# A change to a kernel

A Trainium2 kernel in Tile. Each change is traced through the code before it is run; then its result is given, and at the end why.

## The inputs

From the reference program:

~~~python
kernel_name = 'mk_seq_preln_d1_jaxref_r4_85541d'
_drawn_inputs = setup_inputs
def setup_inputs(seed: int=0):
    np.random.seed(seed)
    _w = jnp.asarray
    def _L0_attn_setup():
        import jax, jax.numpy as jnp
        import numpy as np
        B, T, D, H = (64, 128, 256, 256)
        key = jax.random.key(seed)
        k1, k2, k3 = jax.random.split(key, 3)
        scale = 0.02
        return {'x': jax.random.normal(k1, (B, T, D), dtype=jnp.float32), 'Wi': jax.random.normal(k2, (H, D), dtype=jnp.float32) * scale, 'bi': jnp.zeros((H,), dtype=jnp.float32), 'Wh': jax.random.normal(k3, (H, H), dtype=jnp.float32) * scale, 'bh': jnp.zeros((H,), dtype=jnp.float32)}
    _L0_attn_in = _L0_attn_setup()
    def _L0_ffn_setup():
        import jax, jax.numpy as jnp
        import numpy as np
        B, T, D = (4, 512, 256)
        H, DH, E, SEL = (8, 64, 5, 2)
        def _topk_mask(logits, k):
            _, idx = jax.lax.top_k(logits, k)
            return jnp.sum(jax.nn.one_hot(idx, logits.shape[-1], dtype=logits.dtype), axis=-2)
        key = jax.random.key(seed)
        ks = jax.random.split(key, 7)
        s = 0.02
        x = jax.random.normal(ks[0], (B, T, D), dtype=jnp.float32)
        Wq = jax.random.normal(ks[1], (D, H * DH), dtype=jnp.float32) * s
        Wk = jax.random.normal(ks[2], (D, H * DH), dtype=jnp.float32) * s
        Ws = jax.random.normal(ks[3], (D, H * E), dtype=jnp.float32) * s
        Wd = jax.random.normal(ks[4], (D, H * E), dtype=jnp.float32) * s
        Wv = jax.random.normal(ks[5], (E, D, DH), dtype=jnp.float32) * s
        Wo = jax.random.normal(ks[6], (E, DH, D), dtype=jnp.float32) * s
        return {'x': x, 'Wq': Wq, 'Wk': Wk, 'Ws': Ws, 'Wd': Wd, 'Wv': Wv, 'Wo': Wo}
    _L0_ffn_in = _L0_ffn_setup()
    _d = {'L0_attn_x': _L0_attn_in['x'], 'L0_attn_Wi': _L0_attn_in['Wi'], 'L0_attn_bi': _L0_attn_in['bi'], 'L0_attn_Wh': _L0_attn_in['Wh'], 'L0_attn_bh': _L0_attn_in['bh'], 'L0_ffn_Wq': _L0_ffn_in['Wq'], 'L0_ffn_Wk': _L0_ffn_in['Wk'], 'L0_ffn_Ws': _L0_ffn_in['Ws'], 'L0_ffn_Wd': _L0_ffn_in['Wd'], 'L0_ffn_Wv': _L0_ffn_in['Wv'], 'L0_ffn_Wo': _L0_ffn_in['Wo']}
    _x0 = _d['L0_attn_x']
    _d['L0_attn_x'] = jax.random.normal(jax.random.fold_in(jax.random.key(seed), 1), (2, 2048, 256), dtype=_x0.dtype)
    del _x0
    return _d
def setup_inputs(seed=0):
    import zlib
    import numpy as np
    out = dict(_drawn_inputs(seed))
    spreads = {'L0_attn_bi': (0.0, 0.1), 'L0_attn_bh': (0.0, 0.1)}
    factors = {'L0_ffn_Wq': 8.0,
     'L0_ffn_Wk': 8.0,
     'L0_ffn_Ws': 7.448,
     'L0_ffn_Wd': 5.795,
     'L0_ffn_Wv': 2.752,
     'L0_ffn_Wo': 2.773}
    for name, (base, spread) in spreads.items():
        noise = np.random.default_rng([zlib.crc32(name.encode()), seed]).standard_normal(out[name].shape)
        drawn = base * np.exp(spread * noise) if base else spread * noise
        out[name] = jnp.asarray(drawn.astype(out[name].dtype))
    for name, factor in factors.items():
        out[name] = (out[name] * factor).astype(out[name].dtype)
    return out
~~~

## The kernel

This version passes the check below.

~~~python
from contextlib import ExitStack
import concourse.bass as bass
import concourse.tile as tile
from concourse import mybir
from concourse.masks import make_identity
from concourse._compat import with_exitstack
F32 = mybir.dt.float32
I32 = mybir.dt.int32
AF = mybir.ActivationFunctionType
ALU = mybir.AluOpType
AX = mybir.AxisListType
P = 128
EPS = 1e-5
PSUM = bass.MemoryType.PSUM
@with_exitstack
def rnn_then_switchhead_kernel(
    ctx: ExitStack,
    tc: tile.TileContext,
    x: bass.AP,
    WiT: bass.AP,
    bi: bass.AP,
    WhT: bass.AP,
    bh: bass.AP,
    Wq: bass.AP,
    Wk: bass.AP,
    Ws: bass.AP,
    Wd: bass.AP,
    Wv: bass.AP,
    Wo: bass.AP,
    out: bass.AP,
):
    nc = tc.nc
    B, T, D = x.shape
    E, _, DH = Wv.shape
    H = Wq.shape[1] // DH
    KC = D // P
    NCH = T // P
    NP = H // 2
    QB = 512
    NQ = T // QB
    QS = QB // P
    ED = E * DH
    HE = H * E
    SCALE = float(DH) ** -0.5
    const = ctx.enter_context(tc.tile_pool(name="const", bufs=1))
    keep = ctx.enter_context(tc.tile_pool(name="keep", bufs=1))
    rw = ctx.enter_context(ExitStack())
    rconst = rw.enter_context(tc.tile_pool(name="rconst", bufs=1))
    xt = []
    for c in range(NCH):
        t = rconst.tile([P, B, D], F32, tag=f"x{c}", name=f"x{c}")
        xt.append(t)
    dram = ctx.enter_context(tc.tile_pool(name="dram", bufs=1, space=bass.MemoryType.DRAM))
    x1d = dram.tile([NCH, P, B, D], F32, name="x1d")
    xvd = dram.tile([B, NCH // 4, P, 4, DH, E], F32, name="xvd")
    def load_x(c):
        nc.sync.dma_start(
            out=xt[c], in_=x.rearrange("b (n s) d -> s n b d", s=NCH)[c]
        )
    load_x(0)
    wi = rconst.tile([P, KC, D], F32, name="wi")
    wh = rconst.tile([P, KC, D], F32, name="wh")
    bias = rconst.tile([P, 2, KC], F32, name="bias")
    bsum = rconst.tile([P, KC], F32, name="bsum")
    nc.scalar.dma_start(out=wi, in_=WiT.rearrange("(c p) h -> p c h", p=P))
    nc.scalar.dma_start(out=wh, in_=WhT.rearrange("(c p) h -> p c h", p=P))
    with nc.allow_non_contiguous_dma(reason="two columns of biases"):
        nc.scalar.dma_start(out=bias[:, 0, :], in_=bi.rearrange("(c p) -> p c", p=P))
        nc.scalar.dma_start(out=bias[:, 1, :], in_=bh.rearrange("(c p) -> p c", p=P))
    nc.vector.tensor_tensor(bsum, bias[:, 0, :], bias[:, 1, :], ALU.add)
    ident = const.tile([P, P], F32, name="ident")
    make_identity(nc, ident)
    for c in range(1, NCH):
        load_x(c)
    wsd = const.tile([P, KC, 2 * HE], F32, name="wsd")
    nc.scalar.dma_start(out=wsd[:, :, 0:HE], in_=Ws.rearrange("(c p) g -> p c g", p=P))
    nc.scalar.dma_start(out=wsd[:, :, HE:], in_=Wd.rearrange("(c p) g -> p c g", p=P))
    wq = const.tile([P, KC, H * DH], F32, name="wq")
    wk = const.tile([P, KC, H * DH], F32, name="wk")
    wv = const.tile([P, KC, E, DH], F32, name="wv")
    wo = const.tile([P, (ED + P - 1) // P, D], F32, name="wo")
    nc.sync.dma_start(out=wq, in_=Wq.rearrange("(c p) h -> p c h", p=P))
    nc.sync.dma_start(out=wk, in_=Wk.rearrange("(c p) h -> p c h", p=P))
    for kc in range(KC):
        nc.sync.dma_start(
            out=wv[:, kc], in_=Wv[:, kc * P : (kc + 1) * P, :].rearrange("e p k -> p e k")
        )
    wo_rows = Wo.rearrange("e k d -> (e k) d")
    o_chunks = [(i, min(P, ED - i)) for i in range(0, ED, P)]
    nc.vector.memset(wo[:, len(o_chunks) - 1, :], 0.0)
    for i, (r0, n) in enumerate(o_chunks):
        nc.sync.dma_start(out=wo[0:n, i, :], in_=wo_rows[r0 : r0 + n, :])
    ones32 = const.tile([P, 32], F32, name="ones32")
    nc.vector.memset(ones32, 1.0)
    ramp = const.tile([P, E], F32, name="ramp")
    for e in range(E):
        nc.vector.memset(ramp[:, e : e + 1], float(e))
    xn2T = keep.tile([P, KC, B, T], F32, name="xn2T")
    gates_all = keep.tile([P, NCH, B, 2 * HE], F32, name="gates_all")
    def stats(pool, mv, src, nm):
        st = pool.tile([P, 6], F32, tag="ln_st", name=f"st{nm}")
        nc.vector.bn_stats(st, src)
        nc.vector.bn_aggr(mv, st)
    def guess(pool, mv, n, nm):
        neg = pool.tile([P, n], F32, tag=f"ln_m{n}", name=f"m{nm}")
        nc.vector.tensor_scalar(neg, mv[:, :, 0], -1.0, None, ALU.mult)
        v = pool.tile([P, n], F32, tag=f"ln_v{n}", name=f"v{nm}")
        nc.vector.tensor_scalar(v, mv[:, :, 1], EPS, None, ALU.add)
        half = pool.tile([P, n], I32, tag=f"ln_i{n}", name=f"i{nm}")
        nc.vector.tensor_scalar(half, v.bitcast(I32), 1, None, ALU.logical_shift_right)
        y = pool.tile([P, n], I32, tag=f"ln_y{n}", name=f"y{nm}")
        nc.vector.tensor_scalar(y, half, -1.0, float(0x5F3759DF), ALU.mult, ALU.add)
        return neg, v, y.bitcast(F32)
    def newton(pool, v, y, n, steps, nm):
        for k in steps:
            a = pool.tile([P, n], F32, tag=f"ln_a{n}", name=f"a{nm}_{k}")
            nc.vector.scalar_tensor_tensor(a, y, -0.5, y, ALU.mult, ALU.mult)
            h = pool.tile([P, n], F32, tag=f"ln_h{n}", name=f"h{nm}_{k}")
            nc.vector.tensor_tensor(h, a, v, ALU.mult)
            z = pool.tile([P, n], F32, tag=f"ln_z{n}", name=f"z{nm}_{k}")
            nc.vector.scalar_tensor_tensor(z, h, 1.5, y, ALU.add, ALU.mult)
            y = z
        return y
    def scales(pool, mv, n, nm):
        neg, v, y = guess(pool, mv, n, nm)
        return neg, newton(pool, v, y, n, range(4), nm)
    def normalize(dst, src, neg, y, k, eng=nc.gpsimd):
        eng.tensor_scalar(
            dst, src, neg[:, k : k + 1], y[:, k : k + 1], ALU.add, ALU.mult
        )
    def choose(pool, b, c0, n, half, nm, logits):
        gl = gates_all[:, c0 : c0 + n, b, half * HE : (half + 1) * HE]
        g = gl.rearrange("p c (h e) -> p c h e", e=E)
        nc.scalar.copy(logits, gl)
        g0 = logits.rearrange("p c (h e) -> p c h e", e=E)
        rank = pool.tile([P, n, H, E], F32, tag="rank", bufs=1, name=f"rank{nm}")
        nc.scalar.copy(
            rank.rearrange("p c h e -> p (c h) e"),
            ramp.unsqueeze(1).to_broadcast([P, n * H, E]),
        )
        if not half:
            sg = pool.tile([P, n, HE], F32, tag="sg", bufs=1, name=f"sg{nm}")
            nc.scalar.activation(sg, gl, AF.Tanh, scale=0.5)
        later = []
        for d in range(1, E):
            a = pool.tile([P, n, H, E - d], F32, tag=f"later{d}", bufs=1, name=f"lt{nm}_{d}")
            nc.vector.tensor_tensor(a, g0[:, :, :, d:E], g[:, :, :, 0 : E - d], ALU.is_gt)
            later.append(a)
        def count(d):
            lo, hi = rank[:, :, :, 0 : E - d], rank[:, :, :, d:E]
            nc.gpsimd.tensor_tensor(lo, lo, later[d - 1], ALU.add)
            nc.gpsimd.tensor_tensor(hi, hi, later[d - 1], ALU.subtract)
        def take():
            rank_ = rank.rearrange("p c h e -> p c (h e)")
            if half:
                nc.gpsimd.tensor_scalar(gl, rank_, 1.5, None, ALU.is_lt)
                return
            nc.gpsimd.tensor_scalar(sg, sg, 0.5, 0.5, ALU.mult, ALU.add)
            nc.gpsimd.tensor_scalar(rank_, rank_, 1.5, None, ALU.is_lt)
            nc.gpsimd.tensor_tensor(gl, rank_, sg, ALU.mult)
        return [lambda d=d: count(d) for d in range(1, E)] + [take]
    S = NCH
    NS = P
    rst = rw.enter_context(tc.tile_pool(name="rst", bufs=1))
    xi = rst.tile([P, KC, S, B, NS], F32, name="xi")
    hs = rst.tile([P, KC, S, B, NS], F32, name="hs")
    ends = rst.tile([P, KC, B, NS + 1], F32, name="ends")
    ones = rst.tile([P, 1], F32, name="ones")
    nc.vector.memset(ends, 0.0)
    nc.vector.memset(ones, 1.0)
    with tc.tile_pool(name="prep", bufs=3) as pp, tc.tile_pool(
        name="lna", bufs=3
    ) as lnp, tc.tile_pool(name="ps_xi", bufs=4, space=PSUM) as ps_xi, tc.tile_pool(
        name="ps_t", bufs=3, space=PSUM
    ) as ps_t:
        c0 = 0
        for n in (1, 1, 2, 4, 4, 4):
            mv = pp.tile([P, n * B, 2], F32, tag=f"mv{n}", name=f"mva{c0}")
            for c in range(c0, c0 + n):
                for b in range(B):
                    stats(lnp, mv[:, (c - c0) * B + b, :], xt[c][:, b, :], f"a{c}_{b}")
            neg, y = scales(lnp, mv, n * B, f"a{c0}")
            for c in range(c0, c0 + n):
                xn = pp.tile([P, B, D], F32, tag="xn", name=f"xn{c}")
                for b in range(B):
                    normalize(xn[:, b, :], xt[c][:, b, :], neg, y, (c - c0) * B + b)
                tp = ps_t.tile([P, KC, B, P], F32, tag="tp", name=f"tpa{c}")
                for kc in range(KC):
                    for b in range(B):
                        nc.tensor.transpose(
                            tp[:, kc, b, :], xn[:, b, kc * P : (kc + 1) * P], ident
                        )
                xnT = pp.tile([P, KC, B, P], F32, tag="xnT", name=f"xnT{c}")
                nc.scalar.copy(xnT, tp)
                for mc in range(KC):
                    px = ps_xi.tile([P, B, P], F32, tag="px", name=f"px{c}_{mc}")
                    for kc in range(KC):
                        nc.tensor.matmul(
                            px.rearrange("p b n -> p (b n)"),
                            lhsT=wi[:, kc, mc * P : (mc + 1) * P],
                            rhs=xnT[:, kc].rearrange("p b n -> p (b n)"),
                            start=kc == 0,
                            stop=kc == KC - 1,
                        )
                    nc.scalar.activation(
                        xi[:, mc, c], px, AF.Identity, bias=bsum[:, mc : mc + 1]
                    )
            c0 += n
    TOL = 4 * 2.0**-23
    with tc.tile_pool(name="step", bufs=3) as sp, tc.tile_pool(
        name="ps_h", bufs=1, space=PSUM
    ) as ps_h, tc.tile_pool(name="ps_c", bufs=1, space=PSUM) as ps_c:
        def run(nm, from_zero, keep_states):
            prev = None if from_zero else (lambda kc, b: ends[:, kc, b, 0:NS])
            for s in range(S):
                dst = {}
                if keep_states:
                    h = hs[:, :, s]
                elif s == S - 1:
                    h = ends[:, :, :, 1:]
                else:
                    h = sp.tile([P, KC, B, NS], F32, tag="h", name=f"h{nm}_{s}")
                for b in range(B):
                    if prev is None:
                        for mc in range(KC):
                            nc.scalar.activation(h[:, mc, b, :], xi[:, mc, s, b, :], AF.Tanh)
                        continue
                    ph = [
                        ps_h.tile([P, NS], F32, tag=f"ph{b}_{mc}", name=f"ph{nm}_{s}_{b}_{mc}")
                        for mc in range(KC)
                    ]
                    pre = sp.tile([P, KC, NS], F32, tag=f"pre{b}", name=f"pre{nm}_{s}_{b}")
                    for mc in range(KC):
                        for kc in range(KC):
                            nc.tensor.matmul(
                                ph[mc],
                                lhsT=wh[:, kc, mc * P : (mc + 1) * P],
                                rhs=prev(kc, b),
                                start=kc == 0,
                                stop=kc == KC - 1,
                            )
                        nc.vector.tensor_tensor(
                            pre[:, mc, :], ph[mc], xi[:, mc, s, b, :], ALU.add
                        )
                        nc.scalar.activation(h[:, mc, b, :], pre[:, mc, :], AF.Tanh)
                prev = lambda kc, b, h=h: h[:, kc, b, :]
        run("a", True, False)
        run("b", False, True)
        N = KC * B * NS
        off = sp.tile([P, KC, B, NS], F32, tag="off", bufs=1, name="off")
        nc.vector.tensor_tensor(off, hs[:, :, S - 1], ends[:, :, :, 1:], ALU.subtract)
        good = sp.tile([P, KC, B, NS], F32, tag="good", bufs=1, name="good")
        nc.vector.tensor_scalar(good, off, TOL, None, ALU.is_le)
        nc.vector.scalar_tensor_tensor(good, off, -TOL, good, ALU.is_ge, ALU.mult)
        count = sp.tile([P, 1], F32, tag="count", bufs=1, name="count")
        nc.vector.tensor_reduce(count, good.rearrange("p c b n -> p (c b n)"), AX.X, ALU.add)
        pc = ps_c.tile([1, 1], F32, tag="pc", name="pc")
        nc.tensor.matmul(pc, lhsT=count, rhs=ones, start=True, stop=True)
        again = sp.tile([1, 1], I32, tag="again", bufs=1, name="again")
        nc.vector.tensor_scalar(again, pc, float(P * N) - 0.5, None, ALU.is_lt)
        flag = nc.values_load(again[0:1, 0:1], min_val=0, max_val=1)
        with tc.If(flag > 0):
            with tc.For_i(0, NS - 2, 1):
                nc.vector.tensor_copy(ends[:, :, :, 1:], hs[:, :, S - 1])
                run("c", False, True)
    with tc.tile_pool(name="rnn", bufs=2) as rp, tc.tile_pool(
        name="ln", bufs=2
    ) as lnp, tc.tile_pool(name="ps_tb", bufs=2, space=PSUM) as ps_t, tc.tile_pool(
        name="ps_tc", bufs=2, space=PSUM
    ) as ps_c, tc.tile_pool(name="ps_g", bufs=2, space=PSUM) as ps_g, tc.tile_pool(
        name="ps_x", bufs=2, space=PSUM
    ) as ps_x:
        GC = NCH // 2
        for g in range(2):
            mv = rp.tile([P, GC, 2], F32, tag="mv", name=f"mvb{g}")
            for k in range(GC):
                c = g * GC + k
                tp = ps_t.tile([P, B, KC, P], F32, tag="tp", name=f"tpb{c}")
                for b in range(B):
                    for kc in range(KC):
                        nc.tensor.transpose(tp[:, b, kc, :], hs[:, kc, c, b, :], ident)
                nc.vector.tensor_tensor(
                    xt[c], xt[c], tp.rearrange("p b c d -> p b (c d)"), ALU.add
                )
                nc.sync.dma_start(out=x1d[c], in_=xt[c])
                stats(lnp, mv[:, k, :], xt[c][:, 0, :], f"b{c}")
            neg, y = scales(lnp, mv, GC, f"b{g}")
            for k in range(0, GC, 2):
                c = g * GC + k
                xn = rp.tile([P, 2, D], F32, tag="xn2", name=f"xn2_{c}")
                tp = ps_c.tile([P, KC, 2, P], F32, tag="tc", name=f"tpc{c}")
                for o in range(2):
                    eng = nc.vector if o else nc.gpsimd
                    normalize(xn[:, o, :], xt[c + o][:, 0, :], neg, y, k + o, eng)
                    for kc in range(KC):
                        nc.tensor.transpose(
                            tp[:, kc, o, :], xn[:, o, kc * P : (kc + 1) * P], ident
                        )
                nc.scalar.copy(
                    xn2T[:, :, 0, c * P : (c + 2) * P], tp.rearrange("p k o n -> p k (o n)")
                )
                if k % 4 == 0:
                    pg = ps_g.tile([P, 4, 2 * HE], F32, tag="pg", name=f"pg{c}")
                for o in range(2):
                    for kc in range(KC):
                        nc.tensor.matmul(
                            pg[:, k % 4 + o, :],
                            lhsT=xn2T[:, kc, 0, (c + o) * P : (c + o + 1) * P],
                            rhs=wsd[:, kc, :],
                            start=kc == 0,
                            stop=kc == KC - 1,
                        )
                if k % 4 == 2:
                    nc.scalar.copy(gates_all[:, c - 2 : c + 2, 0, :], pg)
            for k in range(GC):
                c = g * GC + k
                px = ps_x.tile([P, E, DH], F32, tag="px", name=f"pxv{c}")
                for kc in range(KC):
                    nc.tensor.matmul(
                        px.rearrange("p e k -> p (e k)"),
                        lhsT=xn2T[:, kc, 0, c * P : (c + 1) * P],
                        rhs=wv[:, kc].rearrange("p e k -> p (e k)"),
                        start=kc == 0,
                        stop=kc == KC - 1,
                    )
                xw = rp.tile([P, DH, E], F32, tag="xw", name=f"xwv{c}")
                if k % 2:
                    nc.vector.tensor_copy(xw, px.rearrange("p e k -> p k e"))
                else:
                    nc.scalar.copy(xw, px.rearrange("p e k -> p k e"))
                nc.sync.dma_start(out=xvd[0, c // 4, :, c % 4], in_=xw)
    rw.close()
    U_T = NCH // 4
    LAG = U_T + 2
    RING = 2 * (LAG + 1) + 2
    big = ctx.enter_context(tc.tile_pool(name="big", bufs=1))
    ap = ctx.enter_context(tc.tile_pool(name="attn", bufs=2))
    ps_s = ctx.enter_context(tc.tile_pool(name="ps_s", bufs=2, space=PSUM))
    ps_o = ctx.enter_context(tc.tile_pool(name="ps_o", bufs=1, space=PSUM))
    ps_m = ctx.enter_context(tc.tile_pool(name="ps_m", bufs=2, space=PSUM))
    def misc(shape, nm):
        return ps_m.tile(shape, F32, tag="m", name=nm)
    heads = [(b, h) for b in range(B) for h in range(H)]
    units = [(i, n) for i in range(len(heads)) for n in range(NQ)]
    NT = len(units) * U_T
    k_of, v_of, q_of, xq_of, y_of = {}, {}, {}, {}, {}
    ring, m_of, mm_of, mx_of, top_of, o_of, den_of = {}, {}, {}, {}, {}, {}, {}
    HC = NCH // 2
    def keys(i, part):
        b, h = heads[i]
        if part == 0:
            k_of[i] = ap.tile([P, HC, P], F32, tag="k", name=f"k{i}")
        pk = misc([P, HC // 2, P], f"pk{i}_{part}")
        c0 = part * HC
        xc = xn2T[:, :, b, :].rearrange("p k (c o n) -> p k c o n", o=2, n=P)
        for kc in range(KC):
            for o in range(2):
                for g in range(0, DH, 32):
                    at_col = o * DH + g
                    nc.tensor.matmul(
                        pk[at_col : at_col + 32],
                        lhsT=wk[:, kc, h * DH + g : h * DH + g + 32],
                        rhs=xc[:, kc, c0 // 2 : (c0 + HC) // 2, o, :],
                        start=kc == 0,
                        stop=kc == KC - 1,
                        tile_position=(0, at_col),
                    )
        nc.scalar.copy(k_of[i][:, c0 // 2 : (c0 + HC) // 2, :], pk)
    def queries(i, part):
        b, h = heads[i]
        pq = misc([P, QB], f"pq{i}_{part}")
        for kc in range(KC):
            for o in range(2):
                n = 2 * part + o
                for g in range(0, DH, 32):
                    at_col = o * DH + g
                    nc.tensor.matmul(
                        pq[at_col : at_col + 32, :],
                        lhsT=wq[:, kc, h * DH + g : h * DH + g + 32],
                        rhs=xn2T[:, kc, b, n * QB : (n + 1) * QB],
                        start=kc == 0,
                        stop=kc == KC - 1,
                        tile_position=(0, at_col),
                    )
        q = ap.tile([P, QB], F32, tag="q", name=f"q{i}_{part}")
        qs = ap.tile([P, QB], F32, tag="qs", name=f"qs{i}_{part}")
        nc.scalar.mul(q, pq, SCALE)
        nc.sync.dma_start(out=qs[0:DH, :], in_=q[DH:P, :])
        nc.sync.dma_start(out=qs[DH:P, :], in_=q[0:DH, :])
        q_of[i, 2 * part] = (q, qs)
        q_of[i, 2 * part + 1] = (qs, q)
    def experts(b, c):
        pv = misc([P, E, DH], f"pv{b}_{c}")
        for kc in range(KC):
            nc.tensor.matmul(
                pv.rearrange("p e k -> p (e k)"),
                lhsT=xn2T[:, kc, b, c * P : (c + 1) * P],
                rhs=wv[:, kc].rearrange("p e k -> p (e k)"),
                start=kc == 0,
                stop=kc == KC - 1,
            )
        xw = ap.tile([P, DH, E], F32, tag="xw", name=f"xw{b}_{c}")
        nc.scalar.copy(xw, pv.rearrange("p e k -> p k e"))
        nc.sync.dma_start(out=xvd[b, c // 4, :, c % 4], in_=xw)
    def fetch(i, part):
        xq = ap.tile([P, 4, DH, E], F32, tag="xq", bufs=1, name=f"xq{i}_{part}")
        nc.sync.dma_start(out=xq, in_=xvd[heads[i][0], part])
        xq_of[i, part] = xq
    def mix(i, part):
        b, h = heads[i]
        if part == 0:
            v_of[i] = ap.tile([P, NCH, DH], F32, tag="v", name=f"v{i}")
        w = gates_all[:, 4 * part : 4 * part + 4, b, h * E : (h + 1) * E]
        wp = misc([P, 4, E], f"wp{i}_{part}")
        nc.vector.tensor_copy(wp, w)
        pr = ap.tile([P, 4, DH, E], F32, tag="pr", bufs=1, name=f"pr{i}_{part}")
        nc.vector.tensor_tensor(
            pr, xq_of.pop((i, part)), wp.unsqueeze(2).to_broadcast([P, 4, DH, E]), ALU.mult
        )
        xq_of["p", i, part] = pr
    def mix_sum(i, part):
        pr = xq_of.pop(("p", i, part))
        nc.vector.tensor_reduce(v_of[i][:, 4 * part : 4 * part + 4, :], pr, AX.X, ALU.add)
    def scores(t):
        i, n = units[t // HC]
        c = t % HC
        ss = ps_s.tile([P, 2, QB], F32, tag="s", name=f"s{t}")
        for o in range(2):
            half = slice(o * DH, (o + 1) * DH)
            nc.tensor.matmul(
                ss[:, o, :],
                lhsT=k_of[i][half, c, :],
                rhs=q_of[i, n][o][half, :],
                start=True,
                stop=True,
            )
        return ss
    def stage(t, ss):
        p = ap.tile([P, 2, QB], F32, tag="p", bufs=RING, name=f"p{t}")
        nc.scalar.copy(p, ss)
        ring[t] = p
    def largest(t, ss):
        u, c = t // HC, t % HC
        if c == 0:
            return
        if c == 1:
            m_of[u] = ap.tile([P, 2, QB], F32, tag="mx", bufs=1, name=f"m{u}")
        m = m_of[u]
        if c < HC - 1:
            nc.vector.tensor_tensor(m, ss, ring[t - 1] if c == 1 else m, ALU.max)
            return
        half = misc([P, QB], f"mh{u}")
        nc.vector.tensor_tensor(half, ss[:, 0, :], m[:, 0, :], ALU.max)
        nc.vector.tensor_tensor(m[:, 1, :], ss[:, 1, :], m[:, 1, :], ALU.max)
        mm_of[u] = ap.tile([P, QB], F32, tag="mm", bufs=1, name=f"mm{u}")
        nc.vector.tensor_tensor(mm_of[u], half, m[:, 1, :], ALU.max)
        m_of.pop(u)
    def turn_max(u):
        pm = misc([P, QS, P], f"pm{u}")
        mm = mm_of.pop(u)
        for s in range(QS):
            nc.tensor.transpose(pm[:, s, :], mm[:, s * P : (s + 1) * P], ident)
        mx_of[u] = (pm, ap.tile([P, QS], F32, tag="mq", name=f"mq{u}"))
    def reduce_max(u):
        pm, mq = mx_of[u]
        nc.vector.tensor_reduce(mq, pm, AX.X, ALU.max)
    def spread_max(u):
        _, mq = mx_of.pop(u)
        if u == len(units) - 1:
            pt = ps_s.tile([P, 2, QB], F32, tag="s", name=f"pt{u}")[:, 0, :]
            pt = pt.rearrange("p (s q) -> p s q", q=P)
        else:
            pt = misc([P, QS, P], f"pt{u}")
        for s in range(QS):
            nc.tensor.transpose(pt[:, s, :], mq[:, s : s + 1].to_broadcast([P, P]), ident)
        pt = pt.rearrange("p s q -> p (s q)")
        top_of[u] = (pt, ap.tile([P, QB], F32, tag="top", name=f"top{u}"))
        nc.scalar.copy(top_of[u][1], pt)
    def subtract(t):
        u, c = t // HC, t % HC
        p = ring[t]
        last = u == len(units) - 1 and c % 2 == 0
        eng, top = (nc.vector, top_of[u][0]) if c == 0 or last else (nc.gpsimd, top_of[u][1])
        eng.tensor_tensor(p, p, top.unsqueeze(1).to_broadcast([P, 2, QB]), ALU.subtract)
    def exponential(t):
        nc.scalar.activation(ring[t], ring[t], AF.Exp)
    def products(t):
        u, c = t // HC, t % HC
        i, _ = units[u]
        if c == 0:
            o_of[u] = ps_o.tile([P, QB], F32, tag="o", name=f"o{u}")
        for o in range(2):
            for g in range(0, DH, 32):
                at_col = o * DH + g
                nc.tensor.matmul(
                    o_of[u][at_col : at_col + 32, :],
                    lhsT=v_of[i][:, 2 * c + o, g : g + 32],
                    rhs=ring[t][:, o, :],
                    start=c == 0,
                    stop=c == HC - 1,
                    tile_position=(0, at_col),
                )
    def sums(t):
        u, c = t // HC, t % HC
        if c == 0:
            den_of[u] = ps_o.tile([P, QB], F32, tag="d", name=f"d{u}")
        for g in range(4):
            nc.tensor.matmul(
                den_of[u][32 * g : 32 * (g + 1), :],
                lhsT=ones32,
                rhs=ring[t + g // 2][:, g % 2, :],
                start=c == 0,
                stop=c == HC - 2,
                tile_position=(0, 32 * g),
            )
        ring.pop(t)
        ring.pop(t + 1)
    def take(u):
        o, d = o_of.pop(u), den_of.pop(u)
        os = ap.tile([P, QB], F32, tag="os", bufs=1, name=f"os{u}")
        nc.scalar.copy(os[0:DH, :], o[0:DH, :])
        nc.scalar.copy(os[DH:P, :], d[DH:P, :])
        nc.vector.tensor_tensor(os[0:DH, :], o[DH:P, :], os[0:DH, :], ALU.add)
        nc.vector.tensor_tensor(os[DH:P, :], d[0:DH, :], os[DH:P, :], ALU.add)
        o_of["s", u] = os
    def weigh(u):
        i, n = units[u]
        b, h = heads[i]
        os = o_of.pop(("s", u))
        po = misc([P, QS, P], f"po{u}")
        for s in range(QS):
            nc.tensor.transpose(po[:, s, :], os[:, s * P : (s + 1) * P], ident)
        den = ap.tile([P, QS], F32, tag="den", name=f"den{u}")
        nc.vector.tensor_reduce(
            den, po.rearrange("p s (g r) -> p s g r", r=32)[:, :, 2:4, 0], AX.X, ALU.add
        )
        rec = po[:, :, DH + 1 : DH + 2]
        nc.vector.reciprocal(rec, den.unsqueeze(2))
        mask = gates_all[:, n * QS : (n + 1) * QS, b, HE + h * E : HE + (h + 1) * E]
        mr = ap.tile([P, QS, E], F32, tag="mr", name=f"mr{u}")
        nc.vector.tensor_tensor(mr, rec.to_broadcast([P, QS, E]), mask, ALU.mult)
        return po, mr
    def masked(dst, po, mr, s, n):
        nc.vector.tensor_tensor(
            dst,
            po[:, s : s + n, 0:DH].unsqueeze(2).to_broadcast([P, n, E, DH]),
            mr[:, s : s + n].unsqueeze(3).to_broadcast([P, n, E, DH]),
            ALU.mult,
        )
    def close(u):
        i, n = units[u]
        b, h = heads[i]
        po, mr = weigh(u)
        if h == 0:
            y_of[b, n] = ap.tile([P, QS, E, DH], F32, tag="y", bufs=NQ, name=f"y{b}_{n}")
        y = y_of[b, n]
        pr = y if h == 0 else ap.tile([P, QS, E, DH], F32, tag="pro", bufs=1, name=f"pro{u}")
        masked(pr, po, mr, 0, QS)
        o_of["p", u] = (y, pr)
    def close_last(u):
        i, n = units[u]
        b, _ = heads[i]
        po, mr = weigh(u)
        y = y_of[b, n]
        pr = ap.tile([P, QS, E, DH], F32, tag="pro", bufs=1, name=f"pro{u}")
        for s in range(QS):
            masked(pr[:, s : s + 1], po, mr, s, 1)
            nc.vector.tensor_tensor(y[:, s], y[:, s], pr[:, s], ALU.add)
    def gather(u):
        y, pr = o_of.pop(("p", u))
        if y is not pr:
            nc.gpsimd.tensor_tensor(y, y, pr, ALU.add)
    yT_of = {}
    yT_all = [big.tile([P, len(o_chunks), P], F32, name=f"yT{k}") for k in range(2)]
    for yT in yT_all:
        nc.gpsimd.memset(yT[:, len(o_chunks) - 1, :], 0.0)
    def turn_out(b, c):
        yf = y_of[b, c // QS][:, c % QS].rearrange("p e k -> p (e k)")
        py = misc([P, len(o_chunks), P], f"py{b}_{c}")
        for k, (r0, m) in enumerate(o_chunks):
            nc.tensor.transpose(py[0:m, k, :], yf[:, r0 : r0 + m], ident)
        yT = yT_all[c % 2]
        full = sum(m == P for _, m in o_chunks)
        nc.scalar.copy(yT[:, 0:full, :], py[:, 0:full, :])
        for k, (r0, m) in enumerate(o_chunks):
            if m < P:
                nc.scalar.copy(yT[0:m, k, :], py[0:m, k, :])
        z = ap.tile([P, D], F32, tag="z", name=f"z{b}_{c}")
        nc.sync.dma_start(out=z, in_=x1d[c, :, b, :])
        yT_of[b, c] = (yT, z)
    def project_out(b, c):
        yT, z = yT_of.pop((b, c))
        pz = misc([P, D], f"pz{b}_{c}")
        for k, (r0, m) in enumerate(o_chunks):
            nc.tensor.matmul(
                pz,
                lhsT=yT[:, k, :],
                rhs=wo[:, k, :],
                start=k == 0,
                stop=k == len(o_chunks) - 1,
            )
        nc.vector.tensor_tensor(z, pz, z, ALU.add)
        nc.sync.dma_start(out=out[b].rearrange("(n s) d -> s n d", s=NCH)[c], in_=z)
    late = {}
    def load_late(b, c):
        late["x", c] = ap.tile([P, D], F32, tag="xl", name=f"xl{b}_{c}_{len(late)}")
        nc.sync.dma_start(out=late["x", c], in_=x1d[c, :, b, :])
    def stats_late(b, c):
        if c == 0:
            late["mv"] = ap.tile([P, NCH, 2], F32, tag="mvl", bufs=1, name=f"mvl{b}")
        stats(ap, late["mv"][:, c, :], late["x", c], f"l{b}_{c}")
    def scales_late(b, part):
        if part == 0:
            late["n"], late["v"], y = guess(ap, late["mv"], NCH, f"l{b}")
        else:
            y = late["s"][1]
        steps = ((0,), (1, 2), (3,))[part]
        late["s"] = late["n"], newton(ap, late["v"], y, NCH, steps, f"l{b}")
    def normalize_late(b, c):
        normalize(late["x", c], late["x", c], *late["s"], c)
    def turn_late(b, c):
        tp = misc([P, KC, P], f"tpl{b}_{c}")
        for kc in range(KC):
            nc.tensor.transpose(tp[:, kc, :], late["x", c][:, kc * P : (kc + 1) * P], ident)
        nc.scalar.copy(xn2T[:, :, b, c * P : (c + 1) * P], tp)
    def logits_late(b, c):
        pg = misc([P, 2 * HE], f"pgl{b}_{c}")
        for kc in range(KC):
            nc.tensor.matmul(
                pg,
                lhsT=xn2T[:, kc, b, c * P : (c + 1) * P],
                rhs=wsd[:, kc, :],
                start=kc == 0,
                stop=kc == KC - 1,
            )
        nc.scalar.copy(gates_all[:, c, b, :], pg)
    def gates(b, part, half, at_once):
        logits = misc([P, HC, HE], f"lg{b}_{part}_{half}")
        todo = choose(ap, b, part * HC, HC, half, f"{b}_{part}_{half}", logits)
        for f in todo if at_once else ():
            f()
        late["c"] = [] if at_once else todo
    def gates_go_on():
        late["c"].pop(0)()
    before, behind = {}, {}
    def at(table, T, f, *a):
        table.setdefault(T, []).append(lambda: f(*a))
    H_T = NQ * U_T
    for part in range(2):
        for half in range(2):
            at(behind, 2 * half + part, gates, 0, part, half, True)
    for i, (b, h) in enumerate(heads):
        T0 = i * H_T
        if i == 0:
            at(before, 0, keys, 0, 1)
        else:
            at(before, T0 - 2 * U_T + 1, keys, i, 0)
            at(before, T0 - 2 * U_T + 3, queries, i, 0)
            at(before, T0 - U_T + 1, keys, i, 1)
        at(before, T0 + 1, queries, i, 1)
        for part in range(4):
            if i == 0:
                T = LAG - 3 + part
                at(behind, T, mix, i, part)
                at(behind, T, mix_sum, i, part)
                at(behind, T - 1 if part else 0, fetch, i, part)
            else:
                T = T0 + U_T * (part - 3)
                if T < LAG + 4:
                    T = LAG + 2 * (part + 1)
                at(behind, T - 1, fetch, i, part)
                at(behind, T, mix, i, part)
                at(before, T + 1, mix_sum, i, part)
        if h == H - 3 and b + 1 < B:
            for c in range(NCH):
                at(behind, T0 + c, experts, b + 1, c)
    for b in range(1, B):
        T0 = (b - 1) * H * H_T + 2 * LAG + 3
        for c in range(NCH):
            T = T0 + c // 2 * U_T
            at(behind, T - 2 + c % 2, load_late, b, c)
            at(behind, T, stats_late, b, c)
        T0 += NCH // 2 * U_T
        for part in range(3):
            at(behind, T0, scales_late, b, part)
            T0 += U_T
        for c in range(NCH):
            T = T0 + 2 * c
            at(behind, T - 2, load_late, b, c)
            at(behind, T, normalize_late, b, c)
            at(behind, T + 2, turn_late, b, c)
            at(before, T + 4, logits_late, b, c)
        T0 += 2 * NCH + U_T
        for part in range(2):
            for half in range(2):
                at(behind, T0, gates, b, part, half, False)
                for k in range(E):
                    at(behind, T0 + 1 + k, gates_go_on)
                T0 += 2 * U_T
        assert T0 <= b * H * H_T
    for u, (i, n) in enumerate(units):
        b, h = heads[i]
        T1 = (u + 1) * U_T
        at(before, T1, turn_max, u)
        at(before, T1, reduce_max, u)
        at(behind, T1, spread_max, u)
        if u == len(units) - 1:
            at(behind, T1 + LAG, close_last, u)
            for s in range(QS):
                at(behind, T1 + LAG + 1 + s, turn_out, b, n * QS + s)
            for s in range(QS):
                at(behind, T1 + LAG + 2 + s, project_out, b, n * QS + s)
            continue
        at(behind, T1 + LAG, close, u)
        at(behind, T1 + LAG + 1, gather, u)
        if h == H - 1:
            for s in range(QS):
                at(behind, T1 + LAG + 2 + s, turn_out, b, n * QS + s)
                at(behind, T1 + LAG + 3 + s, project_out, b, n * QS + s)
    with tc.manual_schedule():
        queries(0, 0)
        keys(0, 0)
        for T in range(NT + LAG + U_T + 5):
            new = [t for t in (2 * T, 2 * T + 1) if T < NT]
            sub = [t for t in (2 * (T - LAG + 1), 2 * (T - LAG + 1) + 1) if 0 <= t < 2 * NT]
            old = [t for t in (2 * (T - LAG), 2 * (T - LAG) + 1) if 0 <= t < 2 * NT]
            u_old = (T - LAG) // U_T - 1
            done = (T - LAG) % U_T == 0 and 0 <= u_old < len(units)
            if done:
                take(u_old)
            if sub and sub[0] % HC == 0:
                subtract(sub[0])
            if old:
                exponential(old[1])
            for t in new:
                ss = scores(t)
                stage(t, ss)
                largest(t, ss)
            for t in sub:
                if t % HC:
                    subtract(t)
            for f in before.pop(T, []):
                f()
            for t in old:
                products(t)
            if old:
                sums(old[0])
            if sub:
                exponential(sub[0])
            for f in behind.pop(T, []):
                f()
        assert not before and not behind
def kernel(
    L0_attn_x,
    L0_attn_Wi,
    L0_attn_bi,
    L0_attn_Wh,
    L0_attn_bh,
    L0_ffn_Wq,
    L0_ffn_Wk,
    L0_ffn_Ws,
    L0_ffn_Wd,
    L0_ffn_Wv,
    L0_ffn_Wo,
):
    import numpy as np
    import concourse.bacc as bacc
    from concourse.bass_utils import run_bass_kernel_spmd
    ins = {
        "x": L0_attn_x,
        "WiT": np.asarray(L0_attn_Wi).T,
        "bi": L0_attn_bi,
        "WhT": np.asarray(L0_attn_Wh).T,
        "bh": L0_attn_bh,
        "Wq": L0_ffn_Wq,
        "Wk": L0_ffn_Wk,
        "Ws": L0_ffn_Ws,
        "Wd": L0_ffn_Wd,
        "Wv": L0_ffn_Wv,
        "Wo": L0_ffn_Wo,
    }
    nc = bacc.Bacc("TRN2", target_bir_lowering=False, num_devices=1)
    arrays, args = {}, []
    for name, a in ins.items():
        a = np.ascontiguousarray(a)
        arrays[f"in_{name}"] = a
        args.append(
            nc.dram_tensor(f"in_{name}", a.shape, mybir.dt.from_np(a.dtype), kind="ExternalInput").ap()
        )
    o = nc.dram_tensor("out_0", tuple(L0_attn_x.shape), F32, kind="ExternalOutput").ap()
    with tile.TileContext(nc) as tc:
        rnn_then_switchhead_kernel(tc, *args, o)
    r = run_bass_kernel_spmd(nc, [arrays], core_ids=[0])
    return r.results[0]["out_0"]
~~~

## The check

Each version is built for the chip and then run in the instruction-level simulator with its race detector on. The run must end, and the outputs must be finite and agree with the reference within bounds. A version can fail by a data race, a semaphore race, a deadlock, NaN or inf, wrong values, a read of memory that it has not written, or a refusal by the build. The simulator fills memory that was never written with NaN and refuses most reads of bytes that still belong to an earlier tile. Tile gives a tile its slot at its first write; tiles of one tag take their slots in the order in which the code first writes them, while other ready work may be reordered; a deadlock over slots is found when the kernel is built. The race detector takes semaphore waits and drains, with what follows from them, as order. Queue order serves between TensorE's matmuls and transposes, except in the row-tile case below; on another engine it does not order a compute instruction's write after an earlier compute instruction's read, whatever the distance. It also counts as data races, when nothing orders them, two engines on one PSUM bank and 32-partition quadrant, reads included; two matmuls from different row tiles of one tiling mode into one bank and quadrant; and two Pool instructions in which different Q7 cores both read or both write the same 16 partitions, the cores being counted from each operand's start partition. A wait on an engine's compute instruction covers its earlier compute instructions. Most reads of SBUF or PSUM bytes last written under another tensor's name are refused, padding included.

## Change 1, to the kernel above

~~~diff
--- before.py
+++ after.py
@@ -52,6 +52,7 @@
         xt.append(t)
     dram = ctx.enter_context(tc.tile_pool(name="dram", bufs=1, space=bass.MemoryType.DRAM))
     x1d = dram.tile([NCH, P, B, D], F32, name="x1d")
+    yd = dram.tile([B, T // 512, P, 4, E, DH], F32, name="yd")
     xvd = dram.tile([B, NCH // 4, P, 4, DH, E], F32, name="xvd")
     def load_x(c):
         nc.sync.dma_start(
@@ -332,7 +333,7 @@
     rw.close()
     U_T = NCH // 4
     LAG = U_T + 2
-    RING = 2 * (LAG + 1) + 2
+    RING = (LAG + 4, LAG + 3)
     big = ctx.enter_context(tc.tile_pool(name="big", bufs=1))
     ap = ctx.enter_context(tc.tile_pool(name="attn", bufs=2))
     ps_s = ctx.enter_context(tc.tile_pool(name="ps_s", bufs=2, space=PSUM))
@@ -399,7 +400,7 @@
                 start=kc == 0,
                 stop=kc == KC - 1,
             )
-        xw = ap.tile([P, DH, E], F32, tag="xw", name=f"xw{b}_{c}")
+        xw = ap.tile([P, DH, E], F32, tag="xw", bufs=1, name=f"xw{b}_{c}")
         nc.scalar.copy(xw, pv.rearrange("p e k -> p k e"))
         nc.sync.dma_start(out=xvd[b, c // 4, :, c % 4], in_=xw)
     def fetch(i, part):
@@ -413,14 +414,13 @@
         w = gates_all[:, 4 * part : 4 * part + 4, b, h * E : (h + 1) * E]
         wp = misc([P, 4, E], f"wp{i}_{part}")
         nc.vector.tensor_copy(wp, w)
-        pr = ap.tile([P, 4, DH, E], F32, tag="pr", bufs=1, name=f"pr{i}_{part}")
+        xq = xq_of[i, part]
         nc.vector.tensor_tensor(
-            pr, xq_of.pop((i, part)), wp.unsqueeze(2).to_broadcast([P, 4, DH, E]), ALU.mult
+            xq, xq, wp.unsqueeze(2).to_broadcast([P, 4, DH, E]), ALU.mult
         )
-        xq_of["p", i, part] = pr
     def mix_sum(i, part):
-        pr = xq_of.pop(("p", i, part))
-        nc.vector.tensor_reduce(v_of[i][:, 4 * part : 4 * part + 4, :], pr, AX.X, ALU.add)
+        xq = xq_of.pop((i, part))
+        nc.vector.tensor_reduce(v_of[i][:, 4 * part : 4 * part + 4, :], xq, AX.X, ALU.add)
     def scores(t):
         i, n = units[t // HC]
         c = t % HC
@@ -436,7 +436,7 @@
             )
         return ss
     def stage(t, ss):
-        p = ap.tile([P, 2, QB], F32, tag="p", bufs=RING, name=f"p{t}")
+        p = ap.tile([P, 2, QB], F32, tag=f"p{t % 2}", bufs=RING[t % 2], name=f"p{t}")
         nc.scalar.copy(p, ss)
         ring[t] = p
     def largest(t, ss):
@@ -480,7 +480,7 @@
         u, c = t // HC, t % HC
         p = ring[t]
         last = u == len(units) - 1 and c % 2 == 0
-        eng, top = (nc.vector, top_of[u][0]) if c == 0 or last else (nc.gpsimd, top_of[u][1])
+        eng, top = (nc.vector, top_of[u][0]) if c < 2 or last else (nc.gpsimd, top_of[u][1])
         eng.tensor_tensor(p, p, top.unsqueeze(1).to_broadcast([P, 2, QB]), ALU.subtract)
     def exponential(t):
         nc.scalar.activation(ring[t], ring[t], AF.Exp)
@@ -500,29 +500,33 @@
                     stop=c == HC - 1,
                     tile_position=(0, at_col),
                 )
-    def sums(t):
-        u, c = t // HC, t % HC
-        if c == 0:
+    def fold(t):
+        nc.gpsimd.dma_start(out=ring[t], in_=ring.pop(t + 1), accum_op=ALU.add)
+    def sums(t, t1, first, last):
+        u = t // HC
+        if first:
             den_of[u] = ps_o.tile([P, QB], F32, tag="d", name=f"d{u}")
         for g in range(4):
             nc.tensor.matmul(
                 den_of[u][32 * g : 32 * (g + 1), :],
                 lhsT=ones32,
-                rhs=ring[t + g // 2][:, g % 2, :],
-                start=c == 0,
-                stop=c == HC - 2,
+                rhs=ring[(t, t1)[g // 2]][:, g % 2, :],
+                start=first,
+                stop=last,
                 tile_position=(0, 32 * g),
             )
         ring.pop(t)
-        ring.pop(t + 1)
+        ring.pop(t1)
     def take(u):
-        o, d = o_of.pop(u), den_of.pop(u)
+        o = o_of.pop(u)
         os = ap.tile([P, QB], F32, tag="os", bufs=1, name=f"os{u}")
         nc.scalar.copy(os[0:DH, :], o[0:DH, :])
+        nc.vector.tensor_tensor(os[0:DH, :], o[DH:P, :], os[0:DH, :], ALU.add)
+        o_of["s", u] = os
+    def take_sums(u):
+        d, os = den_of.pop(u), o_of["s", u]
         nc.scalar.copy(os[DH:P, :], d[DH:P, :])
-        nc.vector.tensor_tensor(os[0:DH, :], o[DH:P, :], os[0:DH, :], ALU.add)
         nc.vector.tensor_tensor(os[DH:P, :], d[0:DH, :], os[DH:P, :], ALU.add)
-        o_of["s", u] = os
     def weigh(u):
         i, n = units[u]
         b, h = heads[i]
@@ -551,12 +555,14 @@
         i, n = units[u]
         b, h = heads[i]
         po, mr = weigh(u)
-        if h == 0:
-            y_of[b, n] = ap.tile([P, QS, E, DH], F32, tag="y", bufs=NQ, name=f"y{b}_{n}")
-        y = y_of[b, n]
-        pr = y if h == 0 else ap.tile([P, QS, E, DH], F32, tag="pro", bufs=1, name=f"pro{u}")
+        pr = ap.tile([P, QS, E, DH], F32, tag="pro", bufs=1, name=f"pro{u}")
         masked(pr, po, mr, 0, QS)
-        o_of["p", u] = (y, pr)
+        o_of["p", u] = pr
+    def fetch_y(u):
+        i, n = units[u]
+        b, _ = heads[i]
+        y_of[b, n] = ap.tile([P, QS, E, DH], F32, tag="y", name=f"y{b}_{n}")
+        nc.sync.dma_start(out=y_of[b, n], in_=yd[b, n])
     def close_last(u):
         i, n = units[u]
         b, _ = heads[i]
@@ -567,10 +573,17 @@
             masked(pr[:, s : s + 1], po, mr, s, 1)
             nc.vector.tensor_tensor(y[:, s], y[:, s], pr[:, s], ALU.add)
     def gather(u):
-        y, pr = o_of.pop(("p", u))
-        if y is not pr:
+        i, n = units[u]
+        b, h = heads[i]
+        pr = o_of.pop(("p", u))
+        if h == 0:
+            nc.sync.dma_start(out=yd[b, n], in_=pr)
+        elif h < H - 1:
+            nc.gpsimd.dma_start(out=yd[b, n], in_=pr, accum_op=ALU.add)
+        else:
+            y = y_of[b, n]
             nc.gpsimd.tensor_tensor(y, y, pr, ALU.add)
-    yT_of = {}
+    yT_of = {"n": 0}
     yT_all = [big.tile([P, len(o_chunks), P], F32, name=f"yT{k}") for k in range(2)]
     for yT in yT_all:
         nc.gpsimd.memset(yT[:, len(o_chunks) - 1, :], 0.0)
@@ -579,7 +592,8 @@
         py = misc([P, len(o_chunks), P], f"py{b}_{c}")
         for k, (r0, m) in enumerate(o_chunks):
             nc.tensor.transpose(py[0:m, k, :], yf[:, r0 : r0 + m], ident)
-        yT = yT_all[c % 2]
+        yT = yT_all[yT_of["n"] % 2]
+        yT_of["n"] += 1
         full = sum(m == P for _, m in o_chunks)
         nc.scalar.copy(yT[:, 0:full, :], py[:, 0:full, :])
         for k, (r0, m) in enumerate(o_chunks):
@@ -654,10 +668,10 @@
         if i == 0:
             at(before, 0, keys, 0, 1)
         else:
-            at(before, T0 - 2 * U_T + 1, keys, i, 0)
+            at(before, T0 - 2 * U_T + 2, keys, i, 0)
             at(before, T0 - 2 * U_T + 3, queries, i, 0)
-            at(before, T0 - U_T + 1, keys, i, 1)
-        at(before, T0 + 1, queries, i, 1)
+            at(before, T0 - U_T + 2, keys, i, 1)
+        at(before, T0 + 2, queries, i, 1)
         for part in range(4):
             if i == 0:
                 T = LAG - 3 + part
@@ -665,9 +679,7 @@
                 at(behind, T, mix_sum, i, part)
                 at(behind, T - 1 if part else 0, fetch, i, part)
             else:
-                T = T0 + U_T * (part - 3)
-                if T < LAG + 4:
-                    T = LAG + 2 * (part + 1)
+                T = max(T0 + U_T * (part - 3) + 2, LAG + 2)
                 at(behind, T - 1, fetch, i, part)
                 at(behind, T, mix, i, part)
                 at(before, T + 1, mix_sum, i, part)
@@ -689,7 +701,7 @@
             at(behind, T - 2, load_late, b, c)
             at(behind, T, normalize_late, b, c)
             at(behind, T + 2, turn_late, b, c)
-            at(before, T + 4, logits_late, b, c)
+            at(behind, T + 3, logits_late, b, c)
         T0 += 2 * NCH + U_T
         for part in range(2):
             for half in range(2):
@@ -704,23 +716,29 @@
         at(before, T1, turn_max, u)
         at(before, T1, reduce_max, u)
         at(behind, T1, spread_max, u)
+        outs = [(b, n * QS + s) for s in range(QS)]
         if u == len(units) - 1:
-            at(behind, T1 + LAG, close_last, u)
-            for s in range(QS):
-                at(behind, T1 + LAG + 1 + s, turn_out, b, n * QS + s)
-            for s in range(QS):
-                at(behind, T1 + LAG + 2 + s, project_out, b, n * QS + s)
+            outs = [(b, c) for c in range(n * QS - QS, n * QS + QS)]
+            todo = [(turn_out, *outs[0])]
+            for k, o in enumerate(outs):
+                todo += [(turn_out, *x) for x in outs[k + 1 : k + 2]] + [(project_out, *o)]
+            at(behind, T1 + LAG - 1, fetch_y, u)
+            for x in todo[:3] + [(take_sums, u), (close_last, u)] + todo[3:]:
+                at(behind, T1 + LAG, *x)
             continue
-        at(behind, T1 + LAG, close, u)
-        at(behind, T1 + LAG + 1, gather, u)
+        at(behind, T1 + LAG + 1, take_sums, u)
+        at(behind, T1 + LAG + 2, close, u)
+        at(behind, T1 + LAG + 3, gather, u)
         if h == H - 1:
-            for s in range(QS):
-                at(behind, T1 + LAG + 2 + s, turn_out, b, n * QS + s)
-                at(behind, T1 + LAG + 3 + s, project_out, b, n * QS + s)
+            at(behind, T1 + LAG, fetch_y, u)
+            if u < len(units) - 2:
+                for s in range(QS):
+                    at(behind, T1 + LAG + 4 + s, turn_out, *outs[s])
+                    at(behind, T1 + LAG + 5 + s, project_out, *outs[s])
     with tc.manual_schedule():
         queries(0, 0)
         keys(0, 0)
-        for T in range(NT + LAG + U_T + 5):
+        for T in range(NT + LAG + 1):
             new = [t for t in (2 * T, 2 * T + 1) if T < NT]
             sub = [t for t in (2 * (T - LAG + 1), 2 * (T - LAG + 1) + 1) if 0 <= t < 2 * NT]
             old = [t for t in (2 * (T - LAG), 2 * (T - LAG) + 1) if 0 <= t < 2 * NT]
@@ -736,15 +754,25 @@
                 ss = scores(t)
                 stage(t, ss)
                 largest(t, ss)
-            for t in sub:
-                if t % HC:
-                    subtract(t)
+            if sub and sub[0] % HC:
+                subtract(sub[0])
+            k = T - LAG
+            if 0 < k < NT - U_T + 1:
+                fold(2 * (k - 1))
+            if sub:
+                subtract(sub[1])
             for f in before.pop(T, []):
                 f()
             for t in old:
                 products(t)
-            if old:
-                sums(old[0])
+            if 3 <= k and k % 2 and k - 3 < NT - U_T:
+                t = 2 * (k - 3)
+                sums(t, t + 2, t % HC == 0, t % HC != 0)
+            if NT - 2 <= k < NT:
+                t0 = 2 * (NT - U_T)
+                for t in range(t0, t0 + 4, 2) if k == NT - 2 else ():
+                    sums(t, t + 1, t == t0, False)
+                sums(2 * k, 2 * k + 1, False, k == NT - 1)
             if sub:
                 exponential(sub[0])
             for f in behind.pop(T, []):
~~~

### Trace

1. The hunks in diff order.
   - A DRAM tile `yd` [2, 4, 128, 4, 5, 64] is added.
   - `RING` becomes (10, 9) for tags `p0` and `p1`.
   - `xw` goes to one buffer.
   - `mix` multiplies in place in `xq`, and tag `pr` disappears.
   - `subtract` uses VectorE and the PSUM copy for c < 2.
   - `fold` is a Pool DMA that adds odd tile t+1 into tile t. `sums` takes a pair of tiles plus flags.
   - `take` is split into `take` and `take_sums`.
   - `close`, `fetch_y` and `gather` move the y accumulation into `yd`. `y` goes from four buffers to two.
   - `yT` is chosen by a counter.
   - `keys`, `queries`, `mix` and `logits_late` change their steps.
   - The tail and the main loop are rewritten.

2. Constants: U_T=4, LAG=6, HC=8, 64 units, NT=256, tiles t=0..511, k=T-6. The loop runs T=0..262.

3. Space. A `p` tile is 2*512*4 = 4096 B. Going from 16 to 19 slots adds 12288 B. `pr` frees 5120 B, one `xw` frees 1280 B and two `y` free 10240 B. The net change is -4352 B, so SBUF shrinks. PSUM is still 4 banks for `s`, 2 for `m`, and one each for `o` and `d`, which makes 8.

4. Do the odd slots suffice? Tile 2j+1 is staged at T=j and last read by `fold(2j)` at k=j+1, T=j+7. Staging at T needs the slot of T-9, whose fold was issued at T-2. Nine slots suffice.

5. Do the even slots suffice? `sums(2(k-3), 2(k-3)+2)` runs for odd k, so even j is released at T=j+9 and odd j at T=j+8. Staging at T needs the slot of T-10, released at T-1 for even j and T-2 for odd j. In code order each release precedes the reuse, with ten slots just enough.

6. Are all tiles summed once? First trips: k=1 folds 1 into 0, k=2 folds 3 into 2, and k=3 runs `sums(0,2)` with start. k=5 runs `sums(4,6)` with stop, since 4 % 8 != 0. Middle, unit u: the two calls come at k=4u+3 and 4u+5. The end: folding stops at k=252 with `fold(502)`, and k=253 runs `sums(500,502)`. k=255 has k-3=252, which is not below 252. The last unit then takes (504,505), (506,507), (508,509) at k=254 and (510,511) with stop at k=255. No tile is missed or doubled. `weigh` adds row 0 of groups 2 and 3 of `os`, which hold d2+d0 and d3+d1, so the denominator is complete.

7. Can `fold` change a tile before `products` reads it? `products` for k-1 is issued in the preceding step, and `fold(2(k-1))` follows. The DMA writes `ring[t]` and reads `ring[t+1]`, both pool tiles with tracked accesses, so it waits for TensorE's reads and ScalarE's Exp writes. The page "DMA: Bandwidth & Descriptors" of the Trainium skill says that accumulate belongs to the GpSimd path, and warns that an accumulate beside another access to the same bytes loses writes. Here the destination has no other writer in flight: Exp comes before it, the matmul of `sums` after it, and the slot's next copy after those. Each row is 1024 fp32 and names each element once, and the operands are SBUF to SBUF.

8. Is `den_of` ready for `take_sums`? Unit u's last `sums` is in the body at T=4u+11, and `take_sums` is in `behind` at T1+LAG+1 = 4u+11, after it. Unit u+1 starts `d` at T=4u+13. For u=62, `take_sums` is at 259 and the last unit's `d` starts at 260. For u=63, the last sum is at 261 and `take_sums` at 262. `os` is made at 4u+10, used by `weigh` at 4u+12, and remade at 4u+14. At u=63 it is made at 262, while `weigh(62)` ran at 260. Both halves are written before the transpose.

9. Does the longer use of `pt` block tag `m`? `spread_max(u)` is the last entry of `behind[4u+4]`. `subtract` for c=0 and c=1 comes at T=4u+5, before `before` runs. The new scores there have c=2 and 3, so `largest` takes no misc tile. No later `m` tile displaces `pt`. For the last unit `pt` is in `ps_s`, and scores ended at T=255. VectorE has one PSUM input and one SBUF input.

10. `mix` in place: with one `xq` buffer, does a fetch precede the previous release? Head 0: `behind[3]` runs mix 0, mix_sum 0, then fetch 1; later parts follow the same order, ending at 6. Head 1: T=8, 10, 14, 18, with fetches at 7, 9, 13, 17 and sums in `before` at 9, 11, 15, 19. A general head sums part 3 at T0+3, and the next head fetches at T0+5. `v` is allocated at T0-10, and the head two back was last read at T0-11. Part 3 is needed at T0+12, so it is in time.

11. Moved projections. `keys(i,0)` at T0-6 and `keys(i,1)` at T0-2 precede their uses at T0 and T0+2. `queries(i,1)` at T0+2 precedes T0+8, and its slots were last read at T0-1 by the prior head. `logits_late` at T+3 follows `turn_late` at T+2. The last is at 92, and the gates for b=1 start at 95. `experts` at 80+c follows the turn at 61+2c for c up to 15.

12. `yd`: who writes before a read? h=0 writes the whole `yd[b, n]`, and h=1..6 accumulate 16 steps apart. h=7 fetches it and adds its own `pr`, or `close_last` does. All pass through one DRAM pool tile, tracked as for `xvd`, so each accumulate and the fetch wait for the earlier DMA. That gives eight terms. `pro` is written at 4u+12, read at 4u+13 and rewritten at 4u+16; u=62 reads it at 261 before 262. Shapes agree, [128,4,5,64], 1280 fp32 a row.

13. `y` with two slots: `fetch_y(u)` at 4u+10 needs unit u-2's turns, which end at 4u+9. For u=63 the fetch is at 261, and the final turn of u=61 is also in `behind[261]`, appended earlier. Closed by list order.

14. Tail at 262: project of chunk 7, turn 8, turn 9, project 8, `take_sums`, `close_last`, turn 10, project 9, and so on. Turn 9 reuses chunk 7's `yT` after its project, and turn 10 reuses chunk 8's after its project. Chunks 8..11 use unit 62's y, gathered at 261. Chunks 12..15 come after `close_last`. No entry lies beyond 262, so the assertion holds.

15. Weighing. Slot counts, flags and final trips agree, and every new DMA has tracked operands. The riskiest access is the accumulating DMA `out=ring[t], in_=ring.pop(t + 1)` beside TensorE's reads. It is closed by `products` being issued one step earlier on the same tracked tile and by the matching `sums` coming one or two steps later. The forecast is a pass; what risk is left is mainly in the builder's handling of `accum_op`.

Verdict before the run: it passes the check (chance of passing: 85 in 100).

### Result

The version passed the check. It also gave the right result on a Trainium2 chip.

## Why change 1 passed

A near version deadlocked:

~~~text
DeadlockException: Deadlock detected!
Tile y1_2_13648 (needed by I-13649, InstDMACopy from kernel.py::565) is waiting for a slot of tag 'y' of pool 'attn' (bufs=2); all of that tag's slots are held by y1_1_13478, y1_3_13582.
Tile pz1_6_13746 (needed by I-13747, InstMatmult from kernel.py::609) is waiting for a slot of tag 'm' of pool 'ps_m' (bufs=2); all of that tag's slots are held by po62_13721, pz1_5_13707.
If the tiles on a line above must be live at the same time, raise bufs= for their tag or give some of them another tag.
  line 819, in kernel: with tile.TileContext(nc) as tc:
~~~

From that version to this one:

~~~diff
--- before.py
+++ after.py
@@ -723,5 +723,5 @@
             for k, o in enumerate(outs):
                 todo += [(turn_out, *x) for x in outs[k + 1 : k + 2]] + [(project_out, *o)]
-            at(behind, T1, fetch_y, u)
+            at(behind, T1 + LAG - 1, fetch_y, u)
             for x in todo[:3] + [(take_sums, u), (close_last, u)] + todo[3:]:
                 at(behind, T1 + LAG, *x)
~~~

The tightest place is tag `y`, which now has two slots. The rule comes from the code and the message: a third `y` tile needs an earlier one's last reader, so that reader must not sit behind the new tile's own wait.

In this version `fetch_y` runs at T=254 for unit 61, 258 for unit 62 and, by `at(behind, T1 + LAG - 1, fetch_y, u)`, 261 for unit 63. Unit 60's turns end at 257. Unit 61's last turn stands earlier in the list of 261.

The near version had `at(behind, T1, fetch_y, u)`, which is 256. `y1_3` then took a slot before `y1_2`, and the message shows `y1_2` waiting while `y1_1` and `y1_3` hold both.

The rest of the cycle is likely this. The `z` load of chunk 5 (259) stands behind that fetch (258) on the sync queue, so the add that frees `pz1_5` waits. VectorE's reads of `po62` stand behind that add. `pz1_6` then finds both `m` slots held, and TensorE does not reach the turn of chunk 7, the last reader of `y1_1`. `y1_3` cannot free its slot either, since its turns come at 262.

The trace in hindsight. The forecast was right. Step 13 decided it: it put the last fetch at 261, after unit 61's final turn in the same list, which is the order the near version broke.

Step 10 is false in "Part 3 is needed at T0+12": chunks 12 to 15 are c=6 and 7, first used by `products` at k=T0+3, so T0+9. The sum at T0+3 still precedes it.

The pass on simulator and chip settles the doubt in step 15 about `accum_op` for this kernel. It also agrees with the slot counts of steps 4 and 5.

To carry over. When a tag loses slots and one unit gets its own schedule line, list that tag's first writes in step order and check that each reused slot's last reader is issued before the new tile's first write, including the order within one step's list.
